# A change to a kernel

A Trainium2 kernel in raw Bass. Each change is traced through the code before it is run; then its result is given, and at the end why.

## The inputs

The reference program's inputs, by name, type and shape:

~~~text
x: float32 [3125, 64]
src: int32 [103125]
dst: int32 [103125]
edge_attr_16: float32 [103125, 16]
edge_attr_64: float32 [103125, 64]
edge_attr_9: float32 [103125, 9]
L0_gnn_W_in: float32 [64, 128]
L0_gnn_b_in: float32 [128]
L0_gnn_eW1: float32 [4, 256, 64]
L0_gnn_eb1: float32 [4, 64]
L0_gnn_eW2: float32 [4, 64, 64]
L0_gnn_eb2: float32 [4, 64]
L0_gnn_nW1: float32 [4, 192, 128]
L0_gnn_nb1: float32 [4, 128]
L0_gnn_nW2: float32 [4, 128, 128]
L0_gnn_nb2: float32 [4, 128]
L0_gnn_W_out: float32 [128, 64]
L0_gnn_b_out: float32 [64]
L1_gnn_Wq: float32 [64, 128]
L1_gnn_Cqk: float32 [64, 9, 128]
L1_gnn_Cv: float32 [64, 9, 128]
L1_gnn_k_w1: float32 [64, 64]
L1_gnn_k_b1: float32 [64]
L1_gnn_k_w2: float32 [64, 128]
L1_gnn_k_b2: float32 [128]
L1_gnn_v_w1: float32 [64, 64]
L1_gnn_v_b1: float32 [64]
L1_gnn_v_w2: float32 [64, 128]
L1_gnn_v_b2: float32 [128]
L1_gnn_W_out: float32 [128, 64]
L1_gnn_W_self: float32 [64, 64]
L1_gnn_gamma: float32 [64]
L1_gnn_beta: float32 [64]
L2_gnn_W1: float32 [144, 64]
L2_gnn_b1: float32 [64]
L2_gnn_W2: float32 [64, 64]
L2_gnn_b2: float32 [64]
L2_gnn_W3: float32 [128, 64]
L2_gnn_b3: float32 [64]
~~~

## The kernel

This version passes the check below. Parts that the changes do not touch are left out, as marked.

~~~python
from contextlib import ExitStack
import concourse.bass as bass
from concourse import mybir
ALU = mybir.AluOpType
ACT = mybir.ActivationFunctionType
AX = mybir.AxisListType
F32 = mybir.dt.float32
BF16 = mybir.dt.bfloat16
I32 = mybir.dt.int32
P = 128
N = 3125
NE = 103125
NB = -(-N // P)
NPAD = NB * P
W = 8
EC = -(-NE // P)
ETAIL = NE - (P - 1) * EC
SC = 13
WHOLE = ((0, P - 16), (P - 16, P - 1))
FC = 62
assert EC % SC == 0 and EC % FC == 0
def groups(per):
    return -(-((NE + NB * (per * P - 1)) // (per * P)) * per // W) * W // per
GT = 4
GE = GT * P
PER = {"s": 1, "d": 1}
TILES = {o: groups(PER[o]) * PER[o] for o in "sd"}
G = TILES["d"] // GT
# ... lines 29 to 31 left out
AHEAD = 4
# ... lines 33 to 45 left out
CHUNK = -(-TILES["d"] // (2 * (LAYERS - 1) * GT)) * GT
KC = (S - 1) * D // P
XW = D + OKV
# ... lines 49 to 55 left out
MQ = TILES["d"] // KQ
LQ = MQ * P
assert MQ * KQ == TILES["d"] and KQ * H == P
class Signal:
    def __init__(self, nc, ctx, name):
        self.sem = ctx.enter_context(nc.semaphore("s_" + name))
        self.n = 0
    def at(self, ins, by=1):
        self.n += by
        ins.then_inc(self.sem, by)
class Turn:
# ... lines 67 to 70 left out
    def has(self, s, lag):
        return not self.fixed or self.t - s - lag >= 0
    def i(self, s):
        return self.t - s if self.fixed else self.t * self.u + (self.j - s)
    def buf(self, s, n=2):
        return (self.j - s) % n
    def uses(self, s, n=2):
        return (self.t - s) // n + 1 if self.fixed else self.t * (self.u // n) + (self.j - s) // n + 1
def turns(eng, n, depth, lead, body, unroll=2):
    total = n + depth
    lead = -(-lead // unroll) * unroll
    loops = (n - 1 - lead) // unroll
    if loops < 2:
        lead, loops = total, 0
    for t in range(lead):
        body(Turn(n, unroll, t, t % unroll, True))
    if loops:
        with eng.Fori(lead // unroll, lead // unroll + loops) as r:
            for j in range(unroll):
                body(Turn(n, unroll, r, j, False))
        for t in range(lead + loops * unroll, total):
            body(Turn(n, unroll, t, t % unroll, True))
def build(nc, x_in, src_in, dst_in, ea16, ea64, ea9, L0_W_in, L0_b_in, L0_eW1, L0_eb1, L0_eW2, L0_eb2, L0_nW1,
          L0_nb1, L0_nW2, L0_nb2, L0_W_out, L0_b_out, L1_Wq, L1_Cqk, L1_Cv, L1_k_w1, L1_k_b1, L1_k_w2, L1_k_b2,
          L1_v_w1, L1_v_b1, L1_v_w2, L1_v_b2, L1_W_out, L1_W_self, L1_gamma, L1_beta, L2_W1, L2_b1, L2_W2, L2_b2,
          L2_W3, L2_b3, out):
    with ExitStack() as ctx:
        signals = {}
        def sig(name):
            if name not in signals:
                signals[name] = Signal(nc, ctx, name)
            return signals[name]
        def sb(name, shape, dt=F32):
            return ctx.enter_context(nc.sbuf_tensor(name, shape, dt))
        def dram(name, shape, dt=F32):
            return nc.dram_tensor(name, shape, dt, kind="Internal").ap()
        PS = ctx.enter_context(nc.psum_tensor("psum", [P, 8 * 512], F32))
        bank = [PS[:, b * 512:(b + 1) * 512] for b in range(8)]
        pe, dve, act, pool, sp = nc.tensor, nc.vector, nc.scalar, nc.gpsimd, nc.sync
        done = sig("dve_step")
        loaded = sig("loaded")
        def join():
            nc.all_engine_barrier()
        def meet():
            nc.multi_engine_barrier([mybir.EngineType.PE, mybir.EngineType.DVE, mybir.EngineType.Activation, mybir.EngineType.SP])
        def step(ins):
            done.at(ins)
            dve.wait_ge(done.sem, done.n)
        def rows(ap):
            return ap.partition_broadcast(P)
        def col(ap):
            return ap.rearrange("(p a) -> p a", a=1)
        def halves(lo):
            return PS[:, lo * 512:(lo + 2) * 512].rearrange("p (k n) -> p k n", k=2)[:, :, 0:HALF]
        ident = sb("ident", [P, P])
        lane = sb("lane", [P, 1])
        node_iota = sb("node_iota", [P, P])
        ones = sb("ones", [P, P])
        before = sb("before", [P, P])
        real = sb("real", [P, 1])
        onesb = sb("onesb", [3, P], BF16)
        is_part = sb("is_part", [3, 3])
        vtab = dram("vtab", [P, TILES["d"] * H * HD])
        shT = dram("shT", [S, TILES["d"] * P])
        nodeT = dram("nodeT", [1 + TILES["d"] * P])
        lorow = dram("lorow", [EC8 * P], BF16)
        noderow = dram("noderow", [EC8 * P])
        xr2 = dram("xr2", [NPAD, XW])
        iota_done = sig("iota")
        def constants_pool():
            iota_done.at(pool.iota(node_iota[:], [[1, P]], base=0, channel_multiplier=0, allow_small_or_imprecise_dtypes=True))
            iota_done.at(pool.iota(lane[:], [[0, 1]], base=0, channel_multiplier=1, allow_small_or_imprecise_dtypes=True))
        def constants_dve():
            dve.memset(ones[:], 1.0)
            dve.memset(onesb[:], 1.0)
# ... lines 146 to 165 left out
        for o in "sd":
            slots[o] = dram(f"slots_{o}", [TILES[o] * P, 2 if o == "s" else WD])
            keyrow[o] = dram(f"keyrow_{o}", [TILES[o] * P], BF16)
            gidx[o] = sb(f"gidx_{o}", [P, TILES[o]], I32)
            key[o] = sb(f"key_{o}", [P, TILES[o]])
            blk[o] = sb(f"blk_{o}", [1, -(-TILES[o] // (PER[o] * P)) * P], I32)
# ... lines 172 to 174 left out
        xr = dram("xr", [NPAD, D])
# ... lines 176 to 218 left out
        table = tmp("table", [P, TILES["s"], 2])
# ... lines 220 to 259 left out
        slot_rows = dram("slot_rows", [P, TILES["d"] * FD])
# ... lines 261 to 315 left out
        def offsets_dve(o):
            size, GC = PER[o] * P, -(-TILES[o] // (PER[o] * P))
# ... lines 318 to 329 left out
        def blocks_pe(o):
            pe.wait_ge(gb_done.sem, gb_done.n)
            for h in range(-(-TILES[o] // (PER[o] * P))):
# ... lines 333 to 353 left out
        def rows_of_dve(o, at):
            n = TILES[o]
# ... lines 356 to 376 left out
        def pattern_d_sp():
            sp.wait_ge(patterns.sem, patterns.n)
            sp.nop(nofuse=True)
            filled_d.at(sp.dma_start(wide_rows[:, EC:TILES["d"], :], pattern[:].unsqueeze(1).broadcast_to([P, TILES["d"] - EC, WD])), 16)
        def ends_dve():
            step(dve.tensor_scalar(tile_ends[:], gend[0:1, :], -1.0, 0.0, ALU.add, ALU.max))
        def ends_sp(at):
# ... lines 384 to 386 left out
            for b in range(0, NB, CH):
                last = nc.values_load_multi_w_load_instructions(
                    tile_ends[0:1, b:b + CH], engines=[sp.engine], min_val=0, max_val=TILES["d"] - 1,
                    skip_runtime_bounds_check_because="a block's last tile lies before the end of the table")[1]
                for t_ in last:
                    filled_d.at(sp.dma_start(wide_rows[:, bass.ds(t_, 1), :], pattern[:].unsqueeze(1)), 16)
# ... lines 393 to 413 left out
        def digits_of(k, s_):
            i, j = k.i(s_), k.buf(s_)
            dve.tensor_tensor(oh_hi[j][:], iota_ps[:, 0:NB].unsqueeze(1).broadcast_to([P, W, NB]),
                              hi8[:, bass.ds(i * W, W)].unsqueeze(2).broadcast_to([P, W, NB]), ALU.is_equal)
            dve.tensor_tensor(oh_lo[j][:], iota_ps.unsqueeze(1).broadcast_to([P, W, P]),
                              lo8[:, bass.ds(i * W, W)].unsqueeze(2).broadcast_to([P, W, P]), ALU.is_equal).then_inc(digits.sem, 1)
# ... lines 420 to 478 left out
        def first_dve():
            dve.wait_ge(gb_rows.sem, gb_rows.n)
            GC = -(-TILES["d"] // (PER["d"] * P))
            step(dve.tensor_copy(blk["d"][:], PS[0:1, 6 * 512:6 * 512 + GC * P]))
            step(dve.tensor_scalar(snap[1][:, W * NB:(W + 1) * NB], first[:], 1.0, None, ALU.add))
        def places_sp():
            def turn(k):
                if k.live(0):
# ... lines 487 to 490 left out
                    sp.dma_start(lo_bc[j][:], lorow[bass.ds(i * (W * P), W * P)].partition_broadcast(P)).then_inc(lo_in[j].sem, 16)
# ... lines 492 to 494 left out
                    sp.dma_start(node_bc[j][:], noderow[bass.ds(i * (W * P), W * P)].partition_broadcast(P)).then_inc(node_in[j].sem, 16)
# ... lines 496 to 531 left out
        def places_dve():
            def turn(k):
                if k.live(2):
# ... lines 535 to 543 left out
                    dve.tensor_tensor(pos8[:, bass.ds(i * W, W)], nrank[:], ties[j][:], ALU.add).then_inc(picked.sem, 1)
# ... lines 545 to 548 left out
                if k.live(1):
                    i, j = k.i(1), k.buf(1)
                    dve.wait_ge(lo_in[j].sem, lo_in[j].n + k.uses(1) * 16)
# ... lines 552 to 556 left out
                    dve.tensor_copy(nodec[:], node8[:, bass.ds(i * W, W)]).then_inc(column_set.sem, 1)
                    dve.wait_ge(column_set.sem, column_set.n + i + 1)
                    dve.wait_ge(node_in[j].sem, node_in[j].n + k.uses(1) * 16)
# ... lines 560 to 595 left out
        step(dve.scalar_tensor_tensor(rank[:], row["d"][:], float(TILES["d"]), ibuf[:], ALU.mult, ALU.add))
        step(dve.tensor_scalar(member[:], hi8[:, 0:EC], float(NB), float(2 * TILES["d"] * P), ALU.is_ge, ALU.mult))
# ... lines 598 to 672 left out
        def node_products(of, wide):
# ... lines 674 to 701 left out
            def products_sp():
                for i in range(NCH):
                    sp.wait_ge(evicted.sem, evicted.n + i + 1)
                    sp.nop(nofuse=True)
                    sp.dma_start(xr[i * CHN:(i + 1) * CHN, :].rearrange("(b p) f -> p b f", p=P), rows_of[i % 2]).then_inc(kept_in[i % 2].sem, 16)
# ... lines 707 to 726 left out
            for i in range(NCH):
                act.wait_ge(product.sem, product.n + i + 1)
                act.activation(hT[:, i * CHN:(i + 1) * CHN].rearrange("p (k n) -> p k n", k=2), halves(0), ACT.Identity,
                               bias=b_in[:, 0:1]).then_inc(evicted.sem, 1)
        h_pe()
        h_act()
        product.n += NCH
        evicted.n += NCH
        meet()
        first_products()
        nf = -(-EC // EW)
        namesf = ("e_turned", "e_turnT", "e_first", "e_relu", "e_second", "e_out")
        e_turned, e_turnT, e_first, e_relu, e_second, e_out = (sig(x) for x in namesf)
        e_loaded = [sig(f"e_loaded{j}") for j in range(AHEAD)]
        loads = [len(WHOLE) + (min(i * EW, EC - EW) < ETAIL) for i in range(nf)]
        def first_column(i):
            return min(i * EW, EC - EW)
        scattered = [sig(f"scattered{j}") for j in range(2)]
        feats_in = [sig(f"feats_in{j}") for j in range(2)]
        fields_set = sig("fields_set")
        rec_in = sig("rec_in")
        e_gone = [sig(f"e_gone{j}") for j in range(AHEAD)]
        def group_dmas(g):
            return 2 * len(WHOLE) + (2 if ETAIL > g * FC else 0)
        def scatter_s_pool():
            pool.wait_ge(filled_s.sem, filled_s.n)
            pool.wait_ge(rec_set.sem, rec_set.n)
            pool.wait_ge(row_set.sem, rows_s_set)
            pool.nop(nofuse=True)
            for c in range(EC):
                j = c // SC % 2
                if c % SC == 0 and c >= 2 * SC:
                    pool.wait_ge(scattered[j].sem, scattered[j].n)
                    pool.nop(nofuse=True)
                scattered[j].at(pool.indirect_dma_start(
                    slots["s"], bass.IndirectOffsetOnAxis(ap=row["s"][:, c:c + 1], axis=0), rec_s[:, c, :], None,
                    bounds_check=TILES["s"] * P - 1, oob_is_err=False), 16)
        def scatter_d_pool():
            pool.wait_ge(filled_d.sem, filled_d.n)
            pool.wait_ge(row_set.sem, row_set.n)
            pool.nop(nofuse=True)
            for i in range(nf):
                j, c0 = i % AHEAD, first_column(i)
                pool.wait_ge(e_out.sem, i + 1)
                pool.wait_ge(rec_in.sem, i + 1)
                pool.nop(nofuse=True)
                for t in range(i * EW - c0, EW):
                    e_gone[j].at(pool.indirect_dma_start(
                        slots["d"], bass.IndirectOffsetOnAxis(ap=row["d"][:, c0 + t:c0 + t + 1], axis=0),
                        eo[j][:, t, :], None, bounds_check=TILES["d"] * P - 1, oob_is_err=False), 16)
        def rows_gone(eng, i):
            eng.wait_ge(e_gone[i % AHEAD].sem, 16 * EW * (i // AHEAD + 1))
        def records_dve(i):
            j, c0 = i % AHEAD, first_column(i)
            if i >= AHEAD:
                rows_gone(dve, i - AHEAD)
            ring = c0 % (4 * FC)
            rec_in.at(dve.tensor_copy(eo[j][:, :, OKV:WD], rows_d[:].rearrange("p j c r -> p (j c) r")[:, ring:ring + EW, :]))
            g = i * EW // FC + 4
            if g < NG and (g - 3) * FC <= (i + 1) * EW and (g - 3) * FC > i * EW:
                dve.wait_ge(rec_in.sem, rec_in.n)
                fields_dve(g)
        def fields_dve(g):
            j, cols = g % 4, slice(g * FC, (g + 1) * FC)
            fields_set.at(dve.tensor_copy(rows_d[:, j, :, F_OTHER], src[:, cols]))
            fields_set.at(dve.tensor_copy(rows_d[:, j, :, F_KEY], low_d[:, cols]))
            fields_set.at(dve.tensor_copy(rows_d[:, j, :, F_NODE], dst[:, cols]))
            dve.wait_ge(feats_in[g % 2].sem, sum(16 * group_dmas(h) for h in range(g % 2, g + 1, 2)))
            fields_set.at(dve.tensor_copy(rows_d[:, j, :, F_SH:F_SH + S], sh_in[g % 2][:]))
            fields_set.at(dve.tensor_copy(rows_d[:, j, :, F_ATTR:F_ATTR + A], attr_in[g % 2][:]))
        def features_sp(g):
# ... lines 798 to 810 left out
        whole, left = TILES["s"] // P, TILES["s"] % P
# ... lines 812 to 821 left out
        def keys_pe(o, at):
            pe.wait_ge(done.sem, at)
            pe.nop(nofuse=True)
            n = TILES[o]
# ... lines 826 to 829 left out
        def keys_dve(o, to):
            n = TILES[o]
# ... lines 832 to 835 left out
        def keys_sp(o, from_):
            n = TILES[o]
# ... lines 838 to 949 left out
        last_sh = sb("last_sh", [P, TILES["d"]])
        def net_buffers(of):
# ... lines 952 to 954 left out
            return (stack, [nb(f"gi{j}", [P, W], I32) for j in range(AHEAD)], [nb(f"gx{j}", [P, W, D]) for j in range(AHEAD)],
                    [nb(f"msg{j}", [P, W * D]) for j in range(2)], nb("h1", [P, W * D]),
                    [nb(f"pre_s{j}", [P, W * D]) for j in range(2)], nb("aggT", [D, NPAD]), [oh, nb("oh_b", [P, W, P])])
        net, gi, gx, msg, h1, pre_s, aggT, ohs = net_buffers("l0")
        chunks = ctx.enter_context(ExitStack())
        chunk = [chunks.enter_context(nc.sbuf_tensor(f"chunk{j}", [P, CHUNK, FD], F32)) for j in range(2)]
        turnedc = [chunks.enter_context(nc.sbuf_tensor(f"turnedc{j}", [GT * FD, CHUNK // GT * P], F32)) for j in range(2)]
        qst_b = chunks.enter_context(nc.sbuf_tensor("qst_b", [P, CH, D], F32))
        def edge_messages(o, local, feature=None, opening={}):
            n, per = TILES[o] // W, PER[o]
            ng = W // per
            names = ("gi_set", "oht_set", "oh_set", "local_done", "pre_done", "pre_turned", "silu1", "second", "silu2", "summed", "added")
            gi_set, oht_set, oh_set, local_done, pre_done, pre_turned, silu1, second, silu2, summed, added = (sig(x) for x in names)
            keys_in = [sig(f"keys_in{j}") for j in range(2)]
            rows_in = [sig(f"rows_in{j}") for j in range(AHEAD)]
            feat_in = [sig(f"feat_in{j}") for j in range(2)]
            fe_turned, fe_kept = sig("fe_turned"), sig("fe_kept")
            depth, lead = 6, 8
            def messages_sp():
                def turn(k):
                    if k.live(0):
                        i, j = k.i(0), k.buf(0)
                        if k.has(0, 2):
                            sp.wait_ge(oht_set.sem, oht_set.n + i - 1)
                            sp.nop(nofuse=True)
                        sp.dma_start(kr[j][:], keyrow[o][bass.ds(i * (W * P), W * P)].partition_broadcast(P)).then_inc(keys_in[j].sem, 16)
                        if k.fixed and k.t == 2 and "sp" in opening:
                            opening["sp"]()
                        if feature:
                            if k.has(0, 2):
                                sp.wait_ge(fe_turned.sem, fe_turned.n + i - 1)
                                sp.nop(nofuse=True)
                            sp.dma_start(fe[j][:], slot_rows[:, bass.ds(i * (W * FD), W * FD)]).then_inc(feat_in[j].sem, 16)
                turns(sp, n, depth, lead, turn, AHEAD)
            def messages_pool():
                def turn(k):
                    if k.live(0):
                        i, j = k.i(0), k.buf(0, AHEAD)
                        pool.wait_ge(gi_set.sem, gi_set.n + i + 1)
                        if k.has(0, AHEAD):
# ... lines 995 to 1000 stand in the diff
                def turn(k):
                    if k.live(4):
                        i, j = k.i(4), k.buf(4)
                        pe.wait_ge(pre_done.sem, pre_done.n + i + 1)
                        if k.has(4, 1):
                            pe.wait_ge(silu1.sem, silu1.n + i)
                        pe.nop(nofuse=True)
                        for q in range(GT):
                            ins = pe.transpose(bank[1][:, q * P:(q + 1) * P], pre_s[j][:, q * P:(q + 1) * P], ident[:])
                        ins.then_inc(pre_turned.sem, 1)
                    if feature and k.live(3):
                        i, j = k.i(3), k.buf(3)
                        pe.wait_ge(feat_in[j].sem, feat_in[j].n + k.uses(3) * 16)
                        if k.has(3, 1):
                            pe.wait_ge(fe_kept.sem, fe_kept.n + i)
                        pe.nop(nofuse=True)
                        for c_ in range(2):
                            ins = pe.transpose(bank[4][0:4 * FD, c_ * P:(c_ + 1) * P], fe[j][:, c_ * 4 * FD:(c_ + 1) * 4 * FD], ident[:])
                        ins.then_inc(fe_turned.sem, 1)
                    if k.live(3):
                        i, j = k.i(3), k.buf(3)
                        pe.wait_ge(oht_set.sem, oht_set.n + i + 1)
                        if feature:
                            pe.wait_ge(fe_kept.sem, fe_kept.n + i + 1)
                        if k.has(3, 1):
                            pe.wait_ge(pre_done.sem, pre_done.n + i)
                        pe.nop(nofuse=True)
                        local(i).then_inc(local_done.sem, 1)
                    if k.live(4):
                        i, j = k.i(4), k.buf(4)
                        pe.wait_ge(silu1.sem, silu1.n + i + 1)
                        if k.has(4, 1):
                            pe.wait_ge(silu2.sem, silu2.n + i)
                        pe.nop(nofuse=True)
                        pe.matmul(bank[2][:, :], onesb[:], b2[:].unsqueeze(1).broadcast_to([3, W, D]), start=True, stop=True)
                        for q in range(GT):
# ... lines 1037 to 1074 left out
            def messages_dve():
                def turn(k):
                    if k.live(0):
                        i, j = k.i(0), k.buf(0, AHEAD)
                        if k.has(0, AHEAD):
                            dve.wait_ge(rows_in[j].sem, rows_in[j].n + (k.uses(0, AHEAD) - 1) * (16 * W))
                        dve.tensor_copy(gi[j][:], gidx[o][:, bass.ds(i * W, W)]).then_inc(gi_set.sem, 1)
                    if k.live(3):
                        i, j = k.i(3), k.buf(3)
                        dve.wait_ge(keys_in[j].sem, keys_in[j].n + k.uses(3) * 16)
# ... lines 1085 to 1087 left out
                    if k.live(5):
# ... lines 1089 to 1091 left out
                        dve.tensor_tensor(
                            ohs[j][:], node_iota[:].unsqueeze(1).broadcast_to([P, W, P]),
                            key[o][:, bass.ds(i * W, W)].unsqueeze(2).broadcast_to([P, W, P]), ALU.is_equal).then_inc(oh_set.sem, 1)
                    if k.live(6):
                        i, j = k.i(6), k.buf(6)
                        dve.wait_ge(summed.sem, summed.n + i + 1)
                        if k.has(6, 1):
                            dve.wait_ge(added.sem, added.n + i)
                        dve.nop(nofuse=True)
                        for h, b in enumerate(blocks_of(dve, o, i)):
                            a = aggT[:, bass.ds(b * P, P)]
                            ins = dve.tensor_tensor(a, a, sums(j, h), ALU.add)
                            if h < ng - 1:
                                ins.then_inc(part_added.sem, 1)
                                dve.wait_ge(part_added.sem, part_added.n + i * (ng - 1) + (h + 1))
                                dve.nop(nofuse=True)
                        ins.then_inc(added.sem, 1)
                    if k.live(3):
                        i, j, r = k.i(3), k.buf(3), k.buf(3, AHEAD)
                        dve.wait_ge(local_done.sem, local_done.n + i + 1)
                        dve.wait_ge(rows_in[r].sem, rows_in[r].n + k.uses(3, AHEAD) * (16 * W))
                        if k.has(3, 2):
                            dve.wait_ge(pre_turned.sem, pre_turned.n + i - 1)
                        dve.tensor_tensor(pre_s[j][:], bank[0][:, :], gx[r][:, :, :].rearrange("p t f -> p (t f)"), ALU.add).then_inc(pre_done.sem, 1)
                turns(dve, n, depth, lead, turn, AHEAD)
            part_added = sig("part_added")
            sum_banks = ((5, 6), (3, 7))
            def sums(j, h):
                return bank[sum_banks[j][h // 4]][0:D, h % 4 * P:(h % 4 + 1) * P]
            join()
            if "chunk" in opening:
                opening["chunk"]()
            messages_sp()
            messages_pool()
            messages_pe()
            messages_act()
            messages_dve()
            for x in names:
                sig(x).n += n
            part_added.n += n * (ng - 1)
            if feature:
                fe_turned.n += n
                fe_kept.n += n
            for j in range(AHEAD):
                rows_in[j].n += 16 * W * len(range(j, n, AHEAD))
            for j in range(2):
                keys_in[j].n += 16 * len(range(j, n, 2))
                if feature:
                    feat_in[j].n += 16 * len(range(j, n, 2))
            if feature:
                join()
        def blocks_of(eng, o, i, tiles=W):
            ng = tiles // PER[o]
            return nc.values_load_multi_w_load_instructions(
                blk[o][0:1, bass.ds(i * ng, ng)], engines=[eng.engine], min_val=0, max_val=NB - 1,
                skip_runtime_bounds_check_because="each counts those of the NB - 1 inner block ends that lie at or before its group")[1]
        def gather_p(i):
            bl = blocks_of(pe, "s", i)
            for t in range(W):
                ins = pe.matmul(bank[0][:, t * D:(t + 1) * D], oht[:, t * P:(t + 1) * P],
                                ptab[:, bass.ds(bl[t // PER["s"]] * D, D)], start=True, stop=True)
            return ins
        qsts = [qst, qst_b]
        z1s = [z1T, hcur]
        kept_in = [sig(f"kept_in{j}") for j in range(2)]
        def layer(l):
            last = l + 1 == LAYERS
            def while_edges_sp():
                if l:
                    features_out_sp(l)
                    node_weights_sp(l)
                if not last:
                    product_weights_sp(l + 1)
            def while_edges_act():
# ... lines 1166 to 1178 left out
        def node_stage(l, last):
# ... lines 1180 to 1277 left out
            def stage_sp():
# ... lines 1279 to 1281 left out
                for i in range(NCH):
                    sp.wait_ge(evicted.sem, evicted.n + i + 1)
                    sp.nop(nofuse=True)
                    sp.dma_start(xr[i * CHN:(i + 1) * CHN, :].rearrange("(b p) f -> p b f", p=P), qsts[i % 2][:]).then_inc(kept_in[i % 2].sem, 16)
# ... lines 1286 to 1305 left out
        def chunk_part(l, h):
            c = 2 * (l - 1) + h
            return c * CHUNK, min(CHUNK, TILES["d"] - c * CHUNK)
# ... lines 1309 to 1325 left out
        def chunk_banks(l):
            m = 0
            for h in range(2):
                ng = chunk_part(l, h)[1] // GT
# ... lines 1330 to 1332 left out
        def chunk_pe(l):
            pe.wait_ge(chunk_in.sem, chunk_in.n)
            kept = chunk_kept.n
            for m, h, g0, ng in chunk_banks(l):
# ... lines 1337 to 1339 left out
                for g in range(ng):
                    ins = pe.transpose(bank[4 + m % 4][0:GT * FD, g * P:(g + 1) * P],
                                       chunk[h][:, (g0 + g) * GT:(g0 + g + 1) * GT, :].rearrange("p t r -> p (t r)"), ident[:])
                chunk_turned.at(ins)
        def chunk_act(l):
            turned = chunk_turned.n - len(list(chunk_banks(l)))
            act.wait_ge(features_out.sem, features_out.n)
            for m, h, g0, ng in chunk_banks(l):
                act.wait_ge(chunk_turned.sem, turned + m + 1)
                chunk_kept.at(act.copy(turnedc[h][:, g0 * P:(g0 + ng) * P], bank[4 + m % 4][0:GT * FD, 0:ng * P]))
        def features_out_sp(l):
            sp.wait_ge(chunk_kept.sem, chunk_kept.n)
            sp.nop(nofuse=True)
            for h in range(2):
                t0, w = chunk_part(l, h)
                to = shT[:, t0 * P:(t0 + w) * P].rearrange("s (g t e) -> s t g e", t=GT, e=P)
                rows_out.at(sp.dma_start(slot_rows[:, t0 * FD:(t0 + w) * FD], chunk[h][:, 0:w, :].rearrange("p t r -> p (t r)")), 16)
                to_n = nodeT[1 + t0 * P:1 + (t0 + w) * P].rearrange("(a g t e) -> a t g e", a=1, t=GT, e=P)
                for t in range(GT):
                    features_out.at(sp.dma_start(to_n[:, t, :, :], turnedc[h][t * FD + F_NODE:t * FD + F_NODE + 1, 0:w // GT * P].rearrange("s (g e) -> s g e", e=P)), 16)
                    features_out.at(sp.dma_start(to[:, t, :, :], turnedc[h][t * FD + F_SH:t * FD + F_SH + S, 0:w // GT * P].rearrange("s (g e) -> s g e", e=P)), 16)
# ... lines 1361 to 1379 left out
        attall = t1("attall", [P, TILES["d"] * H])
# ... lines 1381 to 1399 left out
        def x_rows_sp():
            loaded.at(sp.dma_start(xr2[:, 0:D].rearrange("(b p) f -> p b f", p=P), xn[:]), 16)
# ... lines 1402 to 1430 left out
        sp.nop(nofuse=True)
# ... lines 1432 to 1469 left out
        def y_sp():
            for m in range(NY):
# ... lines 1472 to 1474 left out
                sp.dma_start(xr2[2 * m * P:(2 * m + n_) * P, D:XW].rearrange("(b p) f -> p b f", p=P), yst[j][:, 0:n_, :]).then_inc(y_out[j].sem, 16)
# ... lines 1476 to 1493 left out
        gi1 = [t2(f"gi1{j}", [P, GT], I32) for j in range(2)]
        gx2 = [t2(f"gx2{j}", [P, GT, XW]) for j in range(AHEAD)]
        sh_last = [t2(f"sh_last{j}", [P, GT]) for j in range(2)]
        wkv = [t2(f"wkv{j}", [P, GT, WD]) for j in range(2)]
# ... lines 1498 to 1501 left out
        kv = [t2(f"kv{j}", [P, GT, OKV]) for j in range(2)]
        qk = t2("qk", [P, GT, H * HD])
        att = [t2(f"att{j}", [P, GT * H]) for j in range(2)]
        join()
        names1 = (["gi1_set", "turned1", "xT_set", "xa_set", "sh_set", "gx_read", "q_here", "oht1_set", "qk_set", "att_set", "att_kept"]
                  + [f"{x}{p}" for x in ("main", "sum", "kv") for p in range(GT // 2)])
        s1 = {x: sig(x) for x in names1}
        keys_in1 = [sig(f"keys_in{j}") for j in range(2)]
        rows_in1 = [sig(f"rows_in{j}") for j in range(AHEAD)]
        wrows_in = [sig(f"wrows_in{j}") for j in range(2)]
        feat_in1 = [sig(f"feat_in{j}") for j in range(2)]
        v_out = [sig(f"v_out{j}") for j in range(2)]
        depth1, lead1 = 4, 7
        def upto(eng, name, k, s, lag=0):
            if k.has(s, lag):
                eng.wait_ge(s1[name].sem, s1[name].n + k.i(s) + (1 - lag))
        def logits_sp():
            def turn(k):
                if k.live(0):
                    i, j = k.i(0), k.buf(0)
                    upto(sp, "oht1_set", k, 0, 2)
                    sp.nop(nofuse=True)
                    sp.dma_start(kr[j][:, 0:GE], keyrow["d"][bass.ds(i * GE, GE)].partition_broadcast(P)).then_inc(keys_in1[j].sem, 16)
                    upto(sp, "xa_set", k, 0, 2)
                    sp.nop(nofuse=True)
                    for s_ in range(S - 1):
                        sp.dma_start(shb[j][s_ % SQ * DQ:(s_ % SQ + 1) * DQ, s_ // SQ, :],
                                     shT[s_:s_ + 1, bass.ds(i * GE, GE)].rearrange("a n -> (a n)").partition_broadcast(DQ)).then_inc(feat_in1[j].sem, 16)
            turns(sp, G, depth1, lead1, turn, AHEAD)
        def logits_pool():
            def turn(k):
                if k.live(0):
                    i, j, r = k.i(0), k.buf(0), k.buf(0, AHEAD)
                    upto(pool, "gi1_set", k, 0)
                    upto(pool, "turned1", k, 0, AHEAD)
# ... lines 1537 to 1542 stand in the diff
            def main_x(k, t):
                if k.live(3):
                    j, p = k.buf(3), t // 2
                    upto(pe, "xa_set", k, 3)
                    upto(pe, f"sum{p}", k, 3, 1)
                    pe.nop(nofuse=True)
                    for c in range(KC):
                        ins = pe.matmul(bank[2 + p][:, t % 2 * OKV:(t % 2 + 1) * OKV], xa[j][:, c, t * P:(t + 1) * P], cw[:, c, :],
                                        start=c == 0, stop=c == KC - 1)
                    if t % 2:
                        ins.then_inc(s1[f"main{p}"].sem, 1)
            def turn(k):
                main_x(k, 0)
                if k.live(3):
                    bl = blocks_of(pe, "d", k.i(3), GT)
                main_x(k, 1)
                if k.live(3):
                    i, j = k.i(3), k.buf(3)
                    upto(pe, "oht1_set", k, 3)
                    upto(pe, "qk_set", k, 3, 1)
                    pe.nop(nofuse=True)
                    for t in range(GT):
                        ins = pe.matmul(bank[4][:, t * P:(t + 1) * P], oht1[j][:, t * P:(t + 1) * P], qtab[:, bass.ds(bl[t] * P, P)], start=True, stop=True)
                    ins.then_inc(s1["q_here"].sem, 1)
                if k.live(1):
                    i, j, r = k.i(1), k.buf(1), k.buf(1, AHEAD)
                    pe.wait_ge(rows_in1[r].sem, rows_in1[r].n + k.uses(1, AHEAD) * (16 * GT))
                    upto(pe, "xT_set", k, 1, 1)
                    pe.nop(nofuse=True)
                    for t in range(GT):
                        ins = pe.transpose(bank[0][0:D, t * P:(t + 1) * P], gx2[r][:, t, 0:D], ident[:])
                    ins.then_inc(s1["turned1"].sem, 1)
                main_x(k, 2)
                main_x(k, 3)
            turns(pe, G, depth1, lead1, turn, AHEAD)
        def logits_act():
            def turn(k):
                if k.live(4):
# ... lines 1581 to 1584 left out
                    act.dma_start(vtab[:, bass.ds(i * (GT * H * HD), GT * H * HD)].rearrange("p (t f) -> p t f", f=H * HD),
                                  kv[j][:, :, H * HD:OKV]).then_inc(v_out[j].sem, 16)
                if k.live(2):
# ... lines 1588 to 1591 left out
                    act.dma_start(wkv[j][:], wide_rows[:, bass.ds(i * GT, GT), :]).then_inc(wrows_in[j].sem, 16)
                if k.live(4):
# ... lines 1594 to 1596 left out
                    act.copy(attall[:, bass.ds(i * (GT * H), GT * H)], att[j][:]).then_inc(s1["att_kept"].sem, 1)
# ... lines 1598 to 1605 left out
            turns(act, G, depth1, lead1, turn, AHEAD)
        def logits_dve():
            def factors(k, p, s):
                if k.live(s):
                    j, r = k.buf(s), k.buf(s, AHEAD)
                    upto(dve, f"main{p}", k, s)
                    for t in (2 * p, 2 * p + 1):
                        y = gx2[r][:, t, D:XW]
                        ins = dve.scalar_tensor_tensor(y, y, sh_last[j][:, t:t + 1], bank[2 + p][:, t % 2 * OKV:(t % 2 + 1) * OKV], ALU.mult, ALU.add)
                    ins.then_inc(s1[f"sum{p}"].sem, 1)
                    dve.wait_ge(wrows_in[j].sem, wrows_in[j].n + k.uses(s) * 16)
                    if k.has(s, 2):
                        dve.wait_ge(v_out[j].sem, v_out[j].n + (k.uses(s) - 1) * 16)
                    upto(dve, f"sum{p}", k, s)
                    dve.tensor_tensor(kv[j][:, 2 * p:2 * p + 2, :], gx2[r][:, 2 * p:2 * p + 2, D:XW], wkv[j][:, 2 * p:2 * p + 2, 0:OKV], ALU.mult).then_inc(s1[f"kv{p}"].sem, 1)
# ... lines 1621 to 1623 left out
            def outer_x(k, c):
                if k.live(2):
                    j = k.buf(2)
                    if c == 0:
                        upto(dve, "xT_set", k, 2)
                        dve.wait_ge(feat_in1[j].sem, feat_in1[j].n + k.uses(2) * (16 * (S - 1)))
# ... lines 1630 to 1633 left out
            def turn(k):
                if k.live(0):
                    i, j = k.i(0), k.buf(0)
                    if k.has(0, 2):
                        r = k.buf(2, AHEAD)
                        dve.wait_ge(rows_in1[r].sem, rows_in1[r].n + k.uses(2, AHEAD) * (16 * GT))
                    dve.tensor_copy(gi1[j][:], gidx["d"][:, bass.ds(i * GT, GT)]).then_inc(s1["gi1_set"].sem, 1)
                factors(k, 1, 4)
                if k.live(4):
                    j = k.buf(4)
                    upto(dve, "kv0", k, 4)
                    upto(dve, "kv1", k, 4)
                    upto(dve, "q_here", k, 4)
                    upto(dve, "att_set", k, 4, 1)
                    dve.tensor_tensor(qk[:], kv[j][:, :, 0:H * HD], bank[4][:, :].rearrange("p (t f) -> p t f", t=GT), ALU.mult).then_inc(s1["qk_set"].sem, 1)
                    upto(dve, "qk_set", k, 4)
                    upto(dve, "att_kept", k, 4, 2)
                    dve.tensor_reduce(att[j][:], qk[:].rearrange("p t (h d) -> p (t h) d", d=HD), AX.X, ALU.add).then_inc(s1["att_set"].sem, 1)
                if k.live(2):
                    j = k.buf(2)
                    dve.wait_ge(keys_in1[j].sem, keys_in1[j].n + k.uses(2) * 16)
                    upto(dve, "q_here", k, 2, 2)
                    dve.tensor_scalar(oht1[j], kr[j][:, 0:GE], lane[:, 0:1], None, ALU.is_equal).then_inc(s1["oht1_set"].sem, 1)
                if k.live(3):
                    i, j = k.i(3), k.buf(3)
                    dve.tensor_copy(sh_last[j][:], last_sh[:, bass.ds(i * GT, GT)]).then_inc(s1["sh_set"].sem, 1)
                    upto(dve, "sh_set", k, 3)
                outer_x(k, 0)
                outer_x(k, 1)
                factors(k, 0, 3)
                outer_x(k, 2)
                outer_x(k, 3)
            turns(dve, G, depth1, lead1, turn, AHEAD)
        logits_sp()
        weights2_sp()
        logits_pool()
        logits_pe()
        logits_act()
        logits_dve()
        for x in names1:
            s1[x].n += G
        for j in range(AHEAD):
            rows_in1[j].n += 16 * GT * (G // AHEAD)
        for j in range(2):
            keys_in1[j].n += 16 * (G // 2)
            wrows_in[j].n += 16 * (G // 2)
            feat_in1[j].n += 16 * (S - 1) * (G // 2)
            v_out[j].n += 16 * (G // 2)
            sp.wait_ge(v_out[j].sem, v_out[j].n)
            sp.nop(nofuse=True)
        join()
        loop1.close()
        loop3 = ExitStack()
        def t4(name, shape, dt=F32):
            return loop3.enter_context(nc.sbuf_tensor(name, shape, dt))
        lrow = t4("lrow", [P, LQ])
        run = t4("run", [P, LQ + 1])
        cut = t4("cut", [P, LQ + 1])
        ends = t4("ends", [P, 3])
        erow = oht[0:1, 0:3 * P].rearrange("p (x h k) -> p x h k", x=3, h=H)
        crow = oht[0:1, 3 * P:4 * P].rearrange("p (h k) -> p h k", h=H)
        ctmp = t4("ctmp", [1, H])
        carry = t4("carry", [P, 1])
        nodes_in, rows_turned1, rows_kept1, ends_turned = sig("table_in"), sig("turned"), sig("evicted"), sig("all_summed")
        carry_there, back_turned, less_set, ex_set = sig("totals"), sig("gb"), sig("less"), sig("exp")
        by_tile = attall[:].rearrange("p (k m h) -> p m h k", k=KQ, m=MQ)
        def nodes_sp():
            for h in range(H):
                mine = slice(h * KQ, (h + 1) * KQ)
                nodes_in.at(sp.dma_start(run[mine, 1:LQ + 1], nodeT[1:1 + KQ * LQ].rearrange("(k n) -> k n", n=LQ)), 16)
                nodes_in.at(sp.dma_start(run[mine, 0:1], nodeT[0:KQ * LQ].rearrange("(k n) -> k n", n=LQ)[:, 0:1], allow_slow_non_contiguous=True), 16)
        def rows1_dve():
            step(dve.tensor_copy(cut[:, 0:LQ].rearrange("p (m h k) -> p m h k", m=MQ, h=H), by_tile))
        def rows1_pe():
            pe.wait_ge(done.sem, done.n)
            pe.nop(nofuse=True)
# ... lines 1710 to 1770 left out
        def exp_act():
            act.wait_ge(less_set.sem, less_set.n + MQ // 4)
            for c in range(4):
                part_ = attall[:, c * TILES["d"] * H // 4:(c + 1) * TILES["d"] * H // 4]
# ... lines 1775 to 1812 left out
        G2 = TILES["d"] // W
# ... lines 1814 to 1821 left out
        def sums_sp():
            def turn(k):
                if k.live(0):
# ... lines 1825 to 1827 left out
                    sp.dma_start(v_in[r][:].rearrange("p t f -> p (t f)"), vtab[:, bass.ds(i * (W * H * HD), W * H * HD)]).then_inc(v_here[r].sem, 16)
# ... lines 1829 to 1843 left out
        def sums_act():
            def turn(k):
                if k.live(1):
# ... lines 1847 to 1849 left out
                    act.copy(msg1[j][:, :, 0:H * (HD + 1)].rearrange("p t (h d) -> p t h d", h=H)[:, :, :, HD],
                             attall[:, bass.ds(i * (W * H), W * H)].rearrange("p (t h) -> p t h", h=H)).then_inc(s1["exs"].sem, 1)
            turns(act, G2, depth2, lead2, turn, AHEAD)
        def sums_pool():
            def turn(k):
                if k.live(1):
                    i, j, r = k.i(1), k.buf(1), k.buf(1, AHEAD)
                    upto(pool, "summed1", k, 1, 2)
                    pool.wait_ge(v_here[r].sem, v_here[r].n + k.uses(1, AHEAD) * 16)
                    pool.tensor_tensor(
                        msg1[j][:, :, 0:H * (HD + 1)].rearrange("p t (h d) -> p t h d", h=H)[:, :, :, 0:HD],
                        v_in[r][:].rearrange("p t (h d) -> p t h d", h=H),
                        attall[:, bass.ds(i * (W * H), W * H)].rearrange("p (t h) -> p t h", h=H).unsqueeze(3).broadcast_to([P, W, H, HD]),
                        ALU.mult).then_inc(s1["msg_set"].sem, 1)
            turns(pool, G2, depth2, lead2, turn, AHEAD)
        def sums_dve():
            def turn(k):
                if k.live(1):
                    i, j = k.i(1), k.buf(1)
                    upto(dve, "summed1", k, 1, 2)
                    dve.tensor_tensor(
                        ohs2[j][:], node_iota[:].unsqueeze(1).broadcast_to([P, W, P]),
                        key["d"][:, bass.ds(i * W, W)].unsqueeze(2).broadcast_to([P, W, P]), ALU.is_equal).then_inc(s1["oh1_set"].sem, 1)
                if k.live(3):
# ... lines 1874 to 1876 left out
                    for t, b in enumerate(blocks_of(dve, "d", i)):
                        a = (acc, acc_odd)[t % 2][:, bass.ds(b * AW, AW)]
# ... lines 1879 to 1976 left out
        net, gi, gx, msg, h1, pre_s, aggT, ohs = net_buffers("l2")
# ... lines 1978 to 1995 left out
        def gather_p_features(i):
            bl = blocks_of(pe, "d", i)
            for c_ in range(2):
                for half in range(2):
                    at = (2 * c_ + half) * P
                    pe.matmul(bank[0][:, at:at + P], feT[:, c_ * P:(c_ + 1) * P], w1e[half],
                              start=at == 0, stop=True, skip_group_check=True)
            for t in range(W):
                ins = pe.matmul(bank[0][:, t * D:(t + 1) * D], oht[:, t * P:(t + 1) * P],
                                ptab[:, bass.ds(bl[t // PER["d"]] * D, D)], start=False, stop=True, skip_group_check=True)
# ... lines 2006 to 2030 left out
                    ins = pe.matmul(o, aggT[:, mine], w3b, start=False, stop=True)
                ins.then_inc(product.sem, 1)
        def update2_act():
            for i in range(NCH):
                act.wait_ge(biased.sem, biased.n + i + 1)
                act.activation(qs[i % 2][:], qs[i % 2][:], ACT.Silu).then_inc(silu_done.sem, 1)
        update2_dve()
        update2_pe()
        update2_act()
        for x in (product, biased, silu_done):
            x.n += NCH
        layernorm(xn)
        cv3 = conv[:].rearrange("p (b f) -> p b f", f=D)
        dinv_b = dinv[:].unsqueeze(2).broadcast_to([P, NB, D])
        step(dve.tensor_tensor(sq[:], xn[:], dinv_b, ALU.mult))
        sp.wait_ge(done.sem, done.n)
        sp.nop(nofuse=True)
        loaded.at(sp.dma_start(xr.rearrange("(b p) f -> p b f", p=P), sq[:]), 16)
        sp.wait_ge(loaded.sem, loaded.n)
        sp.nop(nofuse=True)
        join()
        n3 = TILES["d"] // W
        names3 = ("gi_set", "oh_set", "summed", "added")
        gi_set, oh_set, summed, added = (sig(x) for x in names3)
        tile_added = sig("part_added")
        rows_in3 = [sig(f"rows_in{j}") for j in range(AHEAD)]
        def conv_pool():
            def turn(k):
                if k.live(0):
                    i, j = k.i(0), k.buf(0, AHEAD)
                    pool.wait_ge(gi_set.sem, gi_set.n + i + 1)
                    if k.has(0, AHEAD):
# ... lines 2063 to 2068 stand in the diff
            def turn(k):
                if k.live(3):
                    i, j, b = k.i(3), k.buf(3, AHEAD), k.buf(3)
                    pe.wait_ge(oh_set.sem, oh_set.n + i + 1)
                    pe.wait_ge(rows_in3[j].sem, rows_in3[j].n + k.uses(3, AHEAD) * (16 * W))
                    if k.has(3, 2):
                        pe.wait_ge(added.sem, added.n + i - 1)
                    pe.nop(nofuse=True)
                    for t in range(W):
                        ins = pe.matmul(bank[b][:, t * D:(t + 1) * D], ohs[b][:, t, :], gx[j][:, t, :], start=True, stop=True)
                    ins.then_inc(summed.sem, 1)
            turns(pe, n3, 4, 6, turn, AHEAD)
        def conv_dve():
            def turn(k):
                if k.live(0):
                    i, j = k.i(0), k.buf(0, AHEAD)
                    if k.has(0, AHEAD):
                        dve.wait_ge(rows_in3[j].sem, rows_in3[j].n + (k.uses(0, AHEAD) - 1) * (16 * W))
                    dve.tensor_copy(gi[j][:], gidx["d"][:, bass.ds(i * W, W)]).then_inc(gi_set.sem, 1)
                if k.live(3):
                    i, b = k.i(3), k.buf(3)
                    if k.has(3, 2):
                        dve.wait_ge(summed.sem, summed.n + i - 1)
                    dve.tensor_tensor(
                        ohs[b][:], node_iota[:].unsqueeze(1).broadcast_to([P, W, P]),
                        key["d"][:, bass.ds(i * W, W)].unsqueeze(2).broadcast_to([P, W, P]), ALU.is_equal).then_inc(oh_set.sem, 1)
                if k.live(4):
                    i, j = k.i(4), k.buf(4)
                    dve.wait_ge(summed.sem, summed.n + i + 1)
                    if k.has(4, 1):
                        dve.wait_ge(added.sem, added.n + i)
                    dve.nop(nofuse=True)
                    for t, b in enumerate(blocks_of(dve, "d", i)):
                        a = conv[:, bass.ds(b * D, D)]
# ... lines 2103 to 2115 left out
        for j in range(AHEAD):
            rows_in3[j].n += 16 * W * len(range(j, n3, AHEAD))
# ... lines 2118 to 2125 left out
        sp.nop(nofuse=True)
# ... lines 2127 to 2147 left out
~~~

## The check

Each version is built for the chip and then run in the instruction-level simulator with its race detector on. The run must end, and the outputs must be finite and agree with the reference within bounds. A version can fail by a data race, a semaphore race, a deadlock, NaN or inf, wrong values, a read of memory that it has not written, or a refusal by the build. The simulator fills memory that was never written with NaN and refuses most reads of bytes that still belong to an earlier tile.

## Change 1, to the kernel above

~~~diff
--- before.py
+++ after.py
@@ -995,6 +995,10 @@
                             pool.wait_ge(pre_done.sem, pre_done.n + i - (AHEAD - 1))
                         pool.nop(nofuse=True)
                         for c_ in range(W):
+                            if c_ % GT == 0 and k.has(0, 1):
+                                p_ = k.buf(1, AHEAD)
+                                pool.wait_ge(rows_in[p_].sem, rows_in[p_].n + (k.uses(1, AHEAD) * (16 * W) + 16 * (c_ - GT)))
+                                pool.nop(nofuse=True)
                             pool.indirect_dma_start(gx[j][:, c_, :], None, xr, bass.IndirectOffsetOnAxis(ap=gi[j][:, c_:c_ + 1], axis=0)).then_inc(rows_in[j].sem, 16)
                 turns(pool, n, depth, lead, turn, AHEAD)
             def messages_pe():
@@ -1537,6 +1541,10 @@
                     upto(pool, "gx_read", k, 0, AHEAD)
                     pool.nop(nofuse=True)
                     for t in range(GT):
+                        if t % 2 == 0 and k.has(0, 1):
+                            p_ = k.buf(1, AHEAD)
+                            pool.wait_ge(rows_in1[p_].sem, rows_in1[p_].n + (k.uses(1, AHEAD) * (16 * GT) + 16 * (t - 2)))
+                            pool.nop(nofuse=True)
                         pool.indirect_dma_start(gx2[r][:, t, :], None, xr2, bass.IndirectOffsetOnAxis(ap=gi1[j][:, t:t + 1], axis=0)).then_inc(rows_in1[r].sem, 16)
             turns(pool, G, depth1, lead1, turn, AHEAD)
         def logits_pe():
@@ -2063,6 +2071,10 @@
                         pool.wait_ge(summed.sem, summed.n + i - (AHEAD - 1))
                     pool.nop(nofuse=True)
                     for c_ in range(W):
+                        if c_ % GT == 0 and k.has(0, 1):
+                            p_ = k.buf(1, AHEAD)
+                            pool.wait_ge(rows_in3[p_].sem, rows_in3[p_].n + (k.uses(1, AHEAD) * (16 * W) + 16 * (c_ - GT)))
+                            pool.nop(nofuse=True)
                         pool.indirect_dma_start(gx[j][:, c_, :], None, xr, bass.IndirectOffsetOnAxis(ap=gi[j][:, c_:c_ + 1], axis=0)).then_inc(rows_in3[j].sem, 16)
             turns(pool, n3, 4, 6, turn, AHEAD)
         def conv_pe():
~~~

### Trace

1. The diff in order.
   - Hunk 1 (`messages_pool`): before gathers c_ = 0 and 4 of each turn, a Pool wait on `rows_in[p_]`, the previous turn's semaphore, then a nop.
   - Hunk 2 (`logits_pool`): the same before t = 0 and 2, on `rows_in1[p_]`, with 16 * GT = 64 per turn.
   - Hunk 3 (`conv_pool`): the same as hunk 1, on `rows_in3[p_]`.
   - No buffer, bank, shape or operand changes.

2. Index arithmetic, hunk 1, fixed turns. At t = 0, `k.has(0, 1)` gives -1 >= 0, false, so there is no wait. At t = 1, `p_ = (1-1) % 4 = 0` and `uses(1, 4) = 0 // 4 + 1 = 1`. The target is n + 128 - 64 = n + 64 at c_ = 0, and n + 128 at c_ = 4. At t = 4, j = 0, so p_ = 3 and uses = 3 // 4 + 1 = 1, which is group 3 in slot 3. These point at the previous group.

3. Loop turns. `lead` is 8 with unroll 4, so r starts at 2. For j = 0: p_ = (-1) % 4 = 3 and uses = r + (-1) // 4 + 1 = r. At r = 2 the group is 8; its predecessor 7 is the second use of slot 3, so 2 is right. For j = 1, p_ = 0 and uses = r + 1 = 3; group 8 is the third use of slot 0. In the last turns `k.live(0)` encloses the code, and the fixed formula applies again. The targets are the intended numbers.

4. Can the waits hang? The wait in group i needs only increments of group i-1, all eight issued earlier on Pool. Those DMAs wait on nothing after issue. At c_ = 0 at most 64 is needed of 128 issued, and at c_ = 4 all 128. No later instruction is needed, so no cycle forms.

5. Do the bases carry over? `rows_in`, `rows_in1` and `rows_in3` all resolve through `sig(f"rows_in{j}")`. Each phase ends by adding its own total: 16 * W per use, 16 * GT * (G // AHEAD), and 16 * W again. The new waits use the same n as the existing DVE and PE waits, so no stale base appears.

6. What can meet the c_ = 0 wait? In group 1 the target is n + 64 on `rows_in[0]`. Group 0 put eight gathers on that semaphore, each `.then_inc(rows_in[j].sem, 16)`, with no wait between its gathers at t = 0. All eight can be in flight together.

7. Is the order among them fixed by the Pool queue? The Trainium skill's DMA page says that nothing orders DMAs across the 16 engines and that an intermediate semaphore value does not tell which bytes have landed; it recommends one semaphore per in-flight slot. The value n + 64 may be four whole gathers, or partial counts from all eight. Different increments can meet this wait.

8. Does a later group serialize them? In group 2 the wait at c_ = 0 is on `rows_in[1]` at n + 64. Group 1's gathers 0 to 3 were issued after the half wait, and 4 to 7 after group 0's full count. Neither wait covers gathers 0 to 3 of group 1 itself, so increments of 4 to 7 can still land before all of theirs have. The ambiguity recurs every turn.

9. The c_ = 4 wait at n + 128 needs every increment issued so far on that semaphore. The next use of the slot comes three groups later, so this wait is unambiguous.

10. Hunk 2: t = 0 waits for n + 64 - 32 = n + 32 while four gathers of the previous group share the semaphore, so two or more of them can supply it in any mix. t = 2 waits for the full 64. Hunk 3 repeats hunk 1 with eight gathers and half target 64.

11. Is data endangered? Consumers keep full waits: DVE on `k.uses(3, AHEAD) * (16 * W)`, PE on `16 * GT` and `16 * W`. The printed slot-reuse waits stay ahead of the new lines. Early release of the half wait only lets another gather issue into a different slot, so neither a data race nor wrong values follows. For contrast, `scatter_s_pool` throttles with two alternating semaphores and full counts, so its waits lack this ambiguity.

12. Forecast: arithmetic, liveness and data order hold. The half-count waits are met by unordered increments on one semaphore, first in `messages_pool` at group 1. That is a semaphore race wherever the detector does not credit queue order to Pool DMAs. The residual chance of passing is that it does credit it.

Verdict before the run: it fails with a semaphore race (chance of passing: 20 in 100).

### Result

The version failed with a semaphore race.

~~~text
SemaphoreRace: Pool (I-14549) waits for semaphore $178 s_rows_in0 >= 64, which can be met by Pool (I-14524) (incremented it to 16), Pool (I-14527) (incremented it to 32), Pool (I-14530) (incremented it to 48), Pool (I-14533) (incremented it to 64) and also by Pool (I-14536) (incremented it to 80), Pool (I-14539) (incremented it to 96), Pool (I-14542) (incremented it to 112), Pool (I-14545) (incremented it to 128): on hardware the wait may pass after either.
~~~

## Trying a fix

Step 6 found it: group 1's c_ = 0 wait is I-14549, for s_rows_in0 >= 64, and group 0's eight unwaited gathers supply 16 to 128. Steps 8 and 10 extend it. Only the previous group's full count, taken before the first gather, is unambiguous and keeps the cap.

~~~diff
--- before.py
+++ after.py
@@ -996,7 +996,7 @@
                         pool.nop(nofuse=True)
                         for c_ in range(W):
-                            if c_ % GT == 0 and k.has(0, 1):
+                            if c_ == 0 and k.has(0, 1):
                                 p_ = k.buf(1, AHEAD)
-                                pool.wait_ge(rows_in[p_].sem, rows_in[p_].n + (k.uses(1, AHEAD) * (16 * W) + 16 * (c_ - GT)))
+                                pool.wait_ge(rows_in[p_].sem, rows_in[p_].n + k.uses(1, AHEAD) * (16 * W))
                                 pool.nop(nofuse=True)
                             pool.indirect_dma_start(gx[j][:, c_, :], None, xr, bass.IndirectOffsetOnAxis(ap=gi[j][:, c_:c_ + 1], axis=0)).then_inc(rows_in[j].sem, 16)
@@ -1542,7 +1542,7 @@
                     pool.nop(nofuse=True)
                     for t in range(GT):
-                        if t % 2 == 0 and k.has(0, 1):
+                        if t == 0 and k.has(0, 1):
                             p_ = k.buf(1, AHEAD)
-                            pool.wait_ge(rows_in1[p_].sem, rows_in1[p_].n + (k.uses(1, AHEAD) * (16 * GT) + 16 * (t - 2)))
+                            pool.wait_ge(rows_in1[p_].sem, rows_in1[p_].n + k.uses(1, AHEAD) * (16 * GT))
                             pool.nop(nofuse=True)
                         pool.indirect_dma_start(gx2[r][:, t, :], None, xr2, bass.IndirectOffsetOnAxis(ap=gi1[j][:, t:t + 1], axis=0)).then_inc(rows_in1[r].sem, 16)
@@ -2072,7 +2072,7 @@
                     pool.nop(nofuse=True)
                     for c_ in range(W):
-                        if c_ % GT == 0 and k.has(0, 1):
+                        if c_ == 0 and k.has(0, 1):
                             p_ = k.buf(1, AHEAD)
-                            pool.wait_ge(rows_in3[p_].sem, rows_in3[p_].n + (k.uses(1, AHEAD) * (16 * W) + 16 * (c_ - GT)))
+                            pool.wait_ge(rows_in3[p_].sem, rows_in3[p_].n + k.uses(1, AHEAD) * (16 * W))
                             pool.nop(nofuse=True)
                         pool.indirect_dma_start(gx[j][:, c_, :], None, xr, bass.IndirectOffsetOnAxis(ap=gi[j][:, c_:c_ + 1], axis=0)).then_inc(rows_in3[j].sem, 16)
~~~

Each wait now needs all 128, or all 64 in `logits_pool`, issued on that slot's semaphore so far; the slot's next increments come three groups later, behind this wait. At most eight gathers, or four, remain in flight, the same cap as before. All needed increments are already issued, so no deadlock arises. No semaphore or buffer is added; the remaining risk is an unrelated second fault hidden by the first. Chance of passing: 94 in 100.

The patched version passed the check.

The run confirms that full-count waits clear the race and end without deadlock; no hunk was tested alone, and the patched version was not run on a chip. The patch cures the fault but gives up the overlap of one group's first gathers with the previous group's last, and the second wait per group. "Only the previous group's full count" is false: with one semaphore for each half of a group, both waits could ask for the full count of their half, and at most eight gathers would be in flight. "The same cap as before" is false too: n + 64 from partial counts could leave all eight unfinished, so twelve in flight.

## Why change 1 failed

The rule that decides the case is that a wait that needs increments of DMAs in flight is a semaphore race when an increment it did not count is ordered neither after the wait nor after the increments it counted. It comes from the check. The Trainium skill's DMA page gives the ground for it: DMAs are not ordered across the 16 engines. Before the change Pool made no wait on these semaphores in the three functions that the diff touches, and the printed waits of DVE and PE asked for full counts.

On a chip the code shows no data harm: consumers still wait for full counts, and early release only admits gathers into another slot, as the passing kernel without these waits did. A chip was not run.

The trace in hindsight. Steps 6 and 7 decided it, and both hold. Recounted: p_ = 0 and uses = 1 at t = 1; in the loop r starts at 2, group 8 waits on group 7 with uses = 2, and group 9 on group 8 with uses = 3; the `logits_pool` half target is 64 - 32 = 32. The result settles the doubt left in step 12: in judging this wait, the checker does not credit Pool queue order to the increments of these DMAs. The half-count waits in `logits_pool` and `conv_pool` (step 10) are also gone from the patched version; the failing run's message names only the wait in `messages_pool`, so it does not show them racing. The deciding steps rest on printed lines; the constructor and `live` of `Turn`, which steps 2 and 3 use, are left out.

To carry over. When a change adds a wait on a DMA semaphore, count every increment that can be in flight on it at that moment; with several DMAs sharing the semaphore, a target that needs some of these increments but leaves out one that is ordered neither after the wait nor after the increments it counts is a semaphore race even when no data depends on it.
